# A change to a kernel

A Trainium2 kernel in raw Bass. Each change is traced through the code before it is run; then its result is given, and at the end why.

## The kernel

This version passes the check below. Parts that the changes do not touch are left out, as marked.

~~~python
import concourse.bass as bass
from concourse import mybir
from contextlib import ExitStack
B, S, D = 16, 128, 256
KC = D // 128
H, HD = 16, 16
E, TOPK = 4, 2
DFF = 1024
FC = DFF // 128
EM, HM, M = 8, 128, 512
MT = M // 128
UNITS = B * TOPK
# ... lines 13 to 17 left out
W_QKV, W_OUT, W_L1, W_L2 = 0, KC * 3 * D, KC * 4 * D, KC * 4 * D + KC * DFF
W_EXP = W_L2 + FC * D
W_ALL = E * W_EXP
WCH = W_ALL // B
W_CAUS = KC * 4 * D
# ... lines 23 to 29 left out
V_ALL = E * V_EXP
U_S12, U_S3, U_SG, U_SB, U_EG, U_EB, U_GB, U_XB = 0, 256, 512, 640, 768, 896, 1024, 1033
U_ALL = U_XB + EM
R_STAGE, R_TVEC, R_COMB = 0, 2 * TCH + 160, 2304
R_FIN = R_COMB + MT * 3 * D
# ... lines 35 to 41 stand in the diff
    ALU = mybir.AluOpType
    ACT = mybir.ActivationFunctionType
    AX = mybir.AxisListType
    ds = bass.ds
    stack = ExitStack()
    with stack:
        def sb(name, shape, dt=f32):
            return stack.enter_context(nc.sbuf_tensor(name, shape, dt))
        ps = stack.enter_context(nc.psum_tensor("ps", [128, 8, 512], f32))
        x = sb("x", [128, B * D])
# ... lines 52 to 58 stand in the diff
        gate_b = sb("gate_b", [128, E])
        ones = sb("ones", [128, 128])
        gmean = sb("gmean", [128, KC, B])
        gw = sb("gw", [128, KC, E])
# ... lines 63 to 67 left out
        qk = sb("qk", [128, 2 * D])
# ... lines 69 to 71 left out
        khm = sb("khm", [128, KC, 2, 128], bf16)
        klm = sb("klm", [128, KC, 2, 128], bf16)
# ... lines 74 to 88 left out
        xh = sb("xh", [128, KC, 128], bf16)
        xl = sb("xl", [128, KC, 128], bf16)
        h = sb("h", [128, DFF])
        hh = sb("hh", [128, FC, 128], bf16)
        hl = sb("hl", [128, FC, 128], bf16)
# ... lines 94 to 108 left out
        vc = stage[:, :, :].rearrange("p a w -> p (a w)")[:, W_CAUS:W_CAUS + 4 * D]
# ... lines 110 to 112 left out
        comb = vec[:, R_COMB:R_COMB + MT * 3 * D]
# ... lines 114 to 118 left out
        def sem(name):
            return stack.enter_context(nc.semaphore(name))
        (x_in0, x_in1, x_in2, ctx_in00, ctx_in01, ctx_in10, ctx_in11, cst_in, kst_in, mask_in, w_in0, w_in1, vec_in, b1_in, gw_in, wc_in, vc_in,
         tvec_in) = (sem(n) for n in (
# ... lines 123 to 125 left out
        cst_ready, ones_ready, vones_ready, b1_zero, b1_hi, b1_ready, w_hi_ready, w_lo_ready, wc_hi_ready, wc_ready = (
            sem(n) for n in ("cst_ready", "ones_ready", "vones_ready", "b1_zero", "b1_hi", "b1_ready", "w_hi_ready",
                             "w_lo_ready", "wc_hi_ready", "wc_ready"))
        (a_stats, a_var, a_veps, a_rstd, a_q, a_T, a_hi, a_split, a_s, a_m01, a_neg, a_sm, a_sn, a_max, a_bias,
         a_p, a_pT, a_pTs, a_pv, a_rsum, a_keep, a_x, a_gstats, a_gvar, a_gveps, a_grstd, a_g, a_gm, a_gmean) = (
            sem("a_" + n) for n in ("stats", "var", "veps", "rstd", "q", "T", "hi", "split", "s", "m01", "neg", "sm",
                                    "sn", "max", "bias", "p", "pT", "pTs", "pv", "rsum", "keep", "x", "gstats", "gvar",
                                    "gveps", "grstd", "g", "gm", "gmean"))
        g_prod, g_log, g_fill, g_dve, g_exp, g_ready = (
            sem("g_" + n) for n in ("prod", "log", "fill", "dve", "exp", "ready"))
        (y_stats, y_var, y_veps, y_rstd, y_ready, yT_psum, yT_hi, yT_ready) = (
            sem("y_" + n) for n in ("stats", "var", "veps", "rstd", "ready", "T_psum", "T_hi", "T_ready"))
        (qk_psum, v_psum, qk_sb, v_sb, qkT_psum, qkT_hi, qk_split, s_psum, m_max, m_hi, m_split, mT_psum, mT_sb, st_psum,
         pT_a, pT_b, oT_psum, oT_sb, o_row, o_rsum, o_sb, oo_psum, oo_hi, oo_split, proj_psum, ybo_ready) = (
            sem(n) for n in ("qk_psum", "v_psum", "qk_sb", "v_sb", "qkT_psum", "qkT_hi", "qk_split", "s_psum", "m_max", "m_hi",
                             "m_split", "mT_psum", "mT_sb", "st_psum", "pT_a", "pT_b", "oT_psum", "oT_sb", "o_row",
                             "o_rsum", "o_sb", "oo_psum", "oo_hi", "oo_split", "proj_psum", "ybo_ready"))
# ... lines 143 to 159 stand in the diff
        d_xT, d_xhi, d_xsplit, d_gl, d_gb, d_ge, d_sel, d_diff, d_we, d_oT, d_oTs = (
            a_T, a_hi, a_split, a_s, a_bias, a_p, a_max, a_keep, a_pTs, a_pT, a_m01)
        d_bc, d_ohb, d_xm, d_h, d_e, d_var, d_veps, d_rstd, d_gn, d_gg, d_z, d_zT, d_zhi, d_zsplit, d_zm, d_o, d_fin = (
            a_pv, a_neg, a_gm, a_x, a_rsum, a_var, a_veps, a_rstd, a_q, a_g, a_sm, a_sn, a_gstats, a_gvar, a_grstd,
            a_gmean, a_gveps)
        C1, D1 = UNITS + 1, B + 1
# ... lines 166 to 178 left out
        ohb = w_hi[:, free:free + MT * EM * 128].rearrange("p (t e k) -> p t e k", t=MT, k=128)
        free += MT * EM * 128
        xm = w_hi[:, free:free + 2 * EM * 2 * KC * 128].rearrange("p (a e c k) -> p a e c k", a=2, e=EM, k=128)
        free += 2 * EM * 2 * KC * 128
        zm = w_hi[:, free:free + 2 * EM * 2 * 128].rearrange("p (a e c k) -> p a e c k", a=2, e=EM, k=128)
        xT = w_lo[:, T_ALL:T_ALL + MT * 2 * KC * 128].rearrange("p (t c k) -> p t c k", t=MT, k=128)
        zT = w_lo[:, T_ALL + 2048:T_ALL + 2560].rearrange("p (a c k) -> p a c k", a=2, k=128)
        ident = cst[:, C_ID:C_ID + 128]
        mask_eo = [cst[:, C_ME:C_ME + 1], cst[:, C_MO:C_MO + 1]]
        att = ps[:, 0:4, :].rearrange("p g (s k) -> p g s k", k=128)
        selb = kst[:, K_SEL:K_SEL + 512].rearrange("p (s k) -> p s k", k=128)
        causb = kst[:, K_CS:K_CS + 256].rearrange("p (s k) -> p s k", k=128)
# ... lines 191 to 197 stand in the diff
        yca_hi, yca_lo = (ycT_hi, hh), (ycT_lo, hl)
        block = stack.enter_context(nc.Block())
        @block.sync
        def _(sp):
# ... lines 202 to 206 left out
            sp.dma_start(mask_i, mask_d.broadcast_to([128, B * S])).then_inc(mask_in, 16)
# ... lines 208 to 211 left out
            sp.dma_start(kraw, kst_d).then_inc(kst_in, 16)
            sp.dma_start(x[:, 4 * D:], x_d[:, 4 * D:]).then_inc(x_in2, 16)
            sp.dma_start(idx_i[:, 0, :], ib_d).then_inc(idx_in, 16)
# ... lines 215 to 222 stand in the diff
                             vec_d[:, ds(e * V_EXP, V_EXP)].broadcast_to([128, V_EXP])).then_inc(vec_in, 16)
            def next_of_pair(i, parity, with_ctx):
                for j in range(2):
                    sp.wait_ge(w_lo_ready, i * 2 + (j + 1))
                    sp.dma_start(stage[:, j, :], w_d[:, ds(i * (2 * WCH) + (2 + j) * WCH, WCH)]).then_inc(
                        w_in1 if j else w_in0, 16)
                    if with_ctx:
                        sp.wait_ge(a_x, i * 2 + (j + 1))
                        sp.dma_start(ctx_a[parity][j], ctx_d[:, ds(i * (2 * D) + (4 + j) * D, D)]).then_inc(
                            ctx_in[parity][j], 16)
            assert E == PAIRS // 2
# ... lines 234 to 237 left out
            bias_rows(E - 1)
# ... lines 239 to 242 left out
            sp.dma_start(vc, vc_d.broadcast_to([128, 4 * D])).then_inc(vc_in, 16)
            sp.wait_ge(a_x, B)
            sp.dma_start(ctxc[:, :], ctx_d[:, 0:D]).then_inc(c_ctx, 16)
            sp.wait_ge(yT_psum, B + 1)
            sp.dma_start(ctxc[:, :], ctx_d[:, D:2 * D]).then_inc(c_ctx, 16)
            sp.wait_ge(yT_psum, B + 2)
            sp.dma_start(ctxc[:, :], ctx_d[:, 2 * D:3 * D]).then_inc(c_ctx, 16)
            sp.wait_ge(y2_ready, UNITS)
            sp.dma_start(tstage[:, 0, :], tw_d[:, 0:TCH]).then_inc(tw_in0, 16)
            sp.dma_start(tstage[:, 1, :], tw_d[:, TCH:2 * TCH]).then_inc(tw_in1, 16)
            sp.dma_start(tvec, tvec_d.broadcast_to([128, U_ALL])).then_inc(tvec_in, 16)
            sp.dma_start(tg[:, :, :], tg_d).then_inc(tg_in, 16)
            sp.dma_start(row_i[:, 0, :], ibr_d.broadcast_to([128, M])).then_inc(row_in, 16)
            sp.dma_start(row_i[:, 1, :], itr_d.broadcast_to([128, M])).then_inc(row_in, 16)
            sp.dma_start(pos, pos_d.broadcast_to([128, M])).then_inc(row_in, 16)
            def next_weights(c, j):
                sp.wait_ge(tw_lo, c - 1)
                sp.dma_start(tstage[:, j, :], tw_d[:, ds(c * TCH, TCH)]).then_inc(tw_in1 if j else tw_in0, 16)
            def next_context(b):
                sp.wait_ge(yT_psum, b + B)
                sp.dma_start(ctxc[:, :], ctx_d[:, ds(b * D, D)]).then_inc(c_ctx, 16)
            def put_tokens(b):
                sp.wait_ge(s_y, b + C1)
                sp.dma_start(comb_d[ds(b * S, S), 0:D], x[:, ds(b * D, D)]).then_inc(s_comb, 16)
                sp.dma_start(comb_d[ds(b * S, S), D:2 * D], t1[:, :]).then_inc(s_comb, 16)
            def put_shared(b):
                sp.wait_ge(s_sum, b + C1)
                sp.dma_start(shared_d[ds(b * S, S), :], acc[:, :]).then_inc(s_shared, 16)
                sp.dma_start(out[ds(b * S, S), :], fin[:, :]).then_inc(s_out, 16)
# ... lines 272 to 295 left out
            sp.wait_ge(s_shared, 16 * (B + 1))
            sp.wait_ge(s_out, 16 * (B + 1))
            sp.wait_ge(d_out, 16 * MT)
        @block.tensor
        def _(pe):
            mm = nc.tensor.matmul
            def transposed(src, bank, c0, n):
                for j in range(n):
                    last = nc.tensor.transpose(ps[:, bank, c0 + 128 * j:c0 + 128 * (j + 1)], src(j), ident)
                return last
            def split_products(dst, lhs_hi, lhs_lo, rhs_hi, rhs_lo, chunks, first=True, final=True):
                for j in range(chunks):
                    mm(dst, lhs_hi(j), rhs_hi(j), start=(first and j == 0), stop=False)
                    mm(dst, lhs_lo(j), rhs_hi(j), start=False, stop=False)
                    last = mm(dst, lhs_hi(j), rhs_lo(j), start=False, stop=(final and j == chunks - 1))
# ... lines 311 to 313 left out
            def gate_means(i):
                for j in range(2):
                    pe.wait_ge(a_g, i * 2 + (j + 1))
                    for c in range(KC):
                        last = mm(ps[:, 4 * j + 3, c:c + 1], tg2[j][:, 128 * c:128 * c + 128], ones[:, 0:1],
                                  start=True, stop=True)
                    last.then_inc(a_gm, 1)
            def pair(i, parity, gate, turn):
                n = [i * 2 + (j + 1) for j in range(2)]
                ctx = ctx_a[parity]
                for j in range(2):
# ... lines 325 to 327 left out
                    transposed(lambda c: ctx[j][:, 128 * c:128 * c + 128], 4 * j, 256, KC).then_inc(a_T, 1)
# ... lines 329 to 338 left out
                for j in range(2):
                    pe.wait_ge(a_pTs, n[j])
                    if gate is not None:
                        pe.wait_ge(a_gmean, gate * 2 + (j + 1))
# ... lines 343 to 351 left out
            for c in range(KC):
                last = mm(ps[:, 5, 0:B * E], ones[:, :], gprod[:, c, :, :].rearrange("p b e -> p (b e)"),
                          start=(c == 0), stop=(c == KC - 1))
            last.then_inc(g_log, 1)
            def dense(bank, count):
                for _ in range(count):
                    mm(ps[:, bank, :], identb[:, :], kst[:, 0:512], start=True, stop=True)
            def prep(k, with_ctx, bank=4):
                pe.wait_ge(y_ready, k + 1)
                last = transposed(lambda c: y[:, 128 * c:128 * c + 128], bank, 0, KC)
                if with_ctx:
                    pe.wait_ge(c_ctx, (k - (B - 1)) * 16)
                    last = transposed(lambda c: ctxc[:, 128 * c:128 * c + 128], bank, 256, KC)
                last.then_inc(yT_psum, 1)
            def w_of(base, wh, wl, off, stride, width):
# ... lines 367 to 372 stand in the diff
                j, part = i // 3, i % 3
                if base is None:
                    kind, c = j // KC, j % KC
                    src = c if kind == 0 else KC + c
                    dst = ps[:, 5, 0:D] if kind == 2 else ps[:, 4, D * kind:D * kind + D]
                    off, width, wh, wl = W_QKV + kind * D + c * 3 * D, D, wc_hi, wc_lo
                else:
                    kind, c = (0 if j < KC else 2), j % KC
                    src = c
                    dst = ps[:, 5, 0:D] if kind == 2 else ps[:, 4, :]
                    off, width, wh, wl = base + (W_QKV + kind * D + c * 3 * D), (D if kind == 2 else 2 * D), w_hi, w_lo
# ... lines 384 to 386 left out
                rhs = (wh, wh, wl)[part][:, ds(off, width)]
                ins = mm(dst, lhs, rhs, start=(c == 0 and part == 0), stop=(c == KC - 1 and part == 2))
# ... lines 389 to 392 left out
            def qk_transposes(n):
                pe.wait_ge(qk_sb, n + 1)
                transposed(lambda c: qk[:, 128 * c:128 * c + 128], 4, 0, 2 * KC).then_inc(qkT_psum, 1)
            def scores(n, causal):
# ... lines 397 to 401 left out
                for c in range(KC):
                    for g in range(4):
                        r = slice(32 * g, 32 * g + 32)
                        last = mm(att[:, g, 2 * c:2 * c + 2, :], qh[r, c, :], khm[r, c, :, :],
                                  start=not causal, stop=(not causal or c == KC - 1))
                last.then_inc(s_psum, 1)
# ... lines 408 to 411 left out
            def scores_T(n, causal):
# ... lines 413 to 418 left out
                for c in range(KC):
                    for s in range(2):
                        terms = ((khm, qh), (khm, ql), (klm, qh), (None, None))
                        for k, (kt, qt) in enumerate(terms):
                            for g in range(4):
# ... lines 424 to 427 left out
                                last = mm(att[:, g, 2 * c + s, :], lhs, rhs, start=(not causal and k == 0), stop=stop)
                            if 4 * (2 * c + s) + k == 15:
                                last.then_inc(st_psum, 1)
            def values(n, bank):
                pe.wait_ge(v_sb, n + 1)
                for g in range(4):
# ... lines 434 to 437 left out
                    for c in range(KC):
                        for s in range(2):
                            hd = head(g, c, s)
                            a, j = hd // 4, hd % 4
                            last = mm(ps[32 * j:32 * j + 32, bank, 128 * a:128 * a + 128], v[:, hd, :],
                                      pT[:, 4 * g + 2 * c + s, :], start=True, stop=True)
                last.then_inc(oT_psum, 1)
# ... lines 445 to 452 left out
            def out_proj(n, base):
                pe.wait_ge(oo_split, n + 1)
                w = w_of(0, wc_hi, wc_lo, W_OUT, D, D) if base is None else w_of(base, w_hi, w_lo, W_OUT, D, D)
                split_products(ps[:, 5, 0:D], lambda c: ooh[:, c, :], lambda c: ool[:, c, :], *w,
                               KC).then_inc(proj_psum, 1)
            def x1_transposes(n):
                pe.wait_ge(x1_ready, n + 1)
                transposed(lambda c: x1[:, 128 * c:128 * c + 128], 6, 0, KC).then_inc(x1T_psum, 1)
            def hidden(n, half, base, e):
                if half == 0:
# ... lines 463 to 485 stand in the diff
                if j0 == 4:
                    pe.wait_ge(hl_b, n + 1)
                last = split_products(ps[:, 7, 0:D], lambda j: hh[:, j0 + j, :], lambda j: hl[:, j0 + j, :],
                                      lambda j: w_hi[:, ds(base + (W_L2 + (j0 + j) * D), D)],
                                      lambda j: w_lo[:, ds(base + (W_L2 + (j0 + j) * D), D)],
                                      j1 - j0, first=(j0 == 0), final=(j1 == FC))
                if j1 == FC:
                    last.then_inc(ff_psum, 1)
            def expert(u):
                return pe.value_load(chosen[0:1, ds(u, 1)], min_val=0, max_val=E - 1)
# ... lines 496 to 505 left out
            def block(u, j, k, place, next_k, causal_n=False, causal_m=False):
# ... lines 507 to 509 left out
                if f is not None:
                    place(j - 1)
                if not causal_n:
                    place(j)
# ... lines 514 to 521 stand in the diff
                if f is not None:
                    hidden(f, 0, *place(j - 1))
                qk_transposes(m)
                values(n, 0)
# ... lines 526 to 534 stand in the diff
                o_transposes(n, m)
                scores(m, causal_m)
                if f is not None:
                    second(f, 0, 4, place(j - 1)[0])
# ... lines 539 to 544 left out
                    dense(6, 2)
                shift_transpose(m)
                if f is not None:
                    dense(6, 1)
# ... lines 549 to 555 stand in the diff
            place = places(u)
            for i in range(PROJ_QKV):
                projection(0, 0, place(0)[0], i)
            qk_transposes(0)
# ... lines 560 to 574 left out
            def sh_transposes(f):
                pe.wait_ge(s_y, f + C1)
                transposed(lambda c: t1[:, 128 * c:128 * c + 128], 7, 0, KC).then_inc(s_yT, 1)
            def sh_hidden(f):
                pe.wait_ge(s_ysplit, f + C1)
                split_products(ps[:, 7, 256:256 + 2 * HM], lambda c: xh[:, c, :], lambda c: xl[:, c, :],
                               *w_of(0, w_hi, w_lo, T_S12, 2 * HM, 2 * HM), KC).then_inc(s_h, 1)
            def sh_z(g):
                pe.wait_ge(s_z, g + C1)
                transposed(lambda c: h[:, 512:512 + HM], 6, 256, 1).then_inc(s_zT, 1)
            def sh_out(g):
                pe.wait_ge(s_zsplit, g + C1)
                split_products(ps[:, 6, 0:D], lambda c: hh[:, 0, :], lambda c: hl[:, 0, :],
                               *w_of(0, w_hi, w_lo, T_S3, D, D), 1).then_inc(s_o, 1)
            def block_c(b, parts, first_weights=False):
# ... lines 590 to 599 left out
                if "att" in parts:
                    if "sh2" in parts and not (isinstance(b, int) and b == 2):
                        pe.wait_ge(s_sh, b + (C1 - 3))
                    values(n, 6)
                if "sh1" in parts:
                    if first_weights:
                        pe.wait_ge(tw_lo, 2)
                        pe.wait_ge(tw_hi, 2)
# ... lines 608 to 615 left out
                if "next" in parts and "sh1" in parts:
                    pe.wait_ge(s_hb, b + (C1 - 1))
# ... lines 618 to 644 left out
            for t in range(MT):
                last = transposed(lambda c: comb[:, t * 3 * D + D + 128 * c:t * 3 * D + D + 128 * c + 128], 4 + t // 2,
# ... lines 647 to 650 left out
            for t in range(MT):
                pe.wait_ge(d_xsplit, D1 + t // 2)
                last = split_products(ps[:, 3, 16 * t:16 * t + EM + 1], lambda c: xT[:, t, c, :],
                                      lambda c: xT[:, t, KC + c, :], lambda c: tg_h[:, c, :], lambda c: tg_l[:, c, :], KC)
            last.then_inc(d_gl, 1)
            dense(0, 0)
            pe.wait_ge(d_sel, D1)
            for t in range(MT):
                last = nc.tensor.transpose(ps[0:EM, 4, 128 * t:128 * t + 128], dg[:, 7, t, 0:EM], ident)
            last.then_inc(d_oT, 1)
            pe.wait_ge(d_oTs, D1 + 1)
            pe.wait_ge(tb_in, 16)
            def choice(t):
                if t > 0:
                    pe.wait_ge(d_ohb, D1 + t - 1)
                for e in range(EM):
                    last = mm(ps[:, 6 + e // 4, 128 * (e % 4):128 * (e % 4) + 128],
                              identb[0:EM, e:e + 1].broadcast_to([EM, 128]), ohTb[:, 128 * t:128 * t + 128],
                              start=True, stop=True)
                last.then_inc(d_bc, 1)
            def chosen_products(dst, bias, t, masked, chunks, w0, stride):
                mm(dst, ohT[:, 128 * t:128 * t + 128], bias, start=True, stop=False)
                for e in range(EM):
                    for c in range(chunks):
# ... lines 675 to 677 left out
                        last = mm(dst, masked[:, e, c, :], w_lo[:, w], start=False, stop=(e == EM - 1 and c == chunks - 1))
# ... lines 679 to 698 left out
        def _(act):
            A = nc.scalar.activation
            def copy(dst, src):
                return nc.scalar.copy(dst, src)
            act.wait_ge(cst_in, 16)
            copy(identb[:, :], ident)
            def pair(i):
                n = [i * 2 + (j + 1) for j in range(2)]
                for j in range(2):
                    act.wait_ge(a_T, n[j])
                    copy(yca_hi[j][:, 0:4, :], ps[:, 4 * j, :].rearrange("p (c k) -> p c k", k=128)).then_inc(a_hi, 1)
                act.wait_ge(w_in0, i * 16 + 16)
                copy(w_hi[:, ds(i * (2 * WCH), WCH)], stage[:, 0, :]).then_inc(w_hi_ready, 1)
                for j in range(2):
                    act.wait_ge(a_bias, n[j])
                    A(ta[j][:, 0:128], ta[j][:, 128:256], ACT.Exp, bias=mx[:, 8 * j + 1:8 * j + 2], scale=SCALE_A,
                      accum_out=mx[:, 8 * j + 2:8 * j + 3]).then_inc(a_p, 1)
                for j in range(2):
                    act.wait_ge(a_pT, n[j])
                    copy(h[:, 512 + 128 * j:640 + 128 * j], ps[:, 4 * j + 2, 0:128]).then_inc(a_pTs, 1)
                act.wait_ge(w_in1, i * 16 + 16)
                copy(w_hi[:, ds(i * (2 * WCH) + WCH, WCH)], stage[:, 1, :]).then_inc(w_hi_ready, 1)
            pair(0)
            act.wait_ge(kst_in, 16)
            copy(kst[:, :], kraw).then_inc(cst_ready, 1)
# ... lines 724 to 732 stand in the diff
            act.wait_ge(g_dve, 2)
            A(gl[:, 2, :], gl[:, 1, :], ACT.Exp).then_inc(g_exp, 1)
            def prep(k, n, bank=4):
                act.wait_ge(yT_psum, k + 1)
                copy(ycT_hi[:, 0:n, :], ps[:, bank, 0:128 * n].rearrange("p (c k) -> p c k", k=128)).then_inc(yT_hi, 1)
            def qk_hi(n):
                act.wait_ge(qkT_psum, n + 1)
                copy(qh[:, :, :], ps[:, 4, 0:D].rearrange("p (c k) -> p c k", k=128))
                kk = ps[:, 4, D:2 * D].rearrange("p (c k) -> p c k", k=128)
                for s in range(2):
                    last = A(khm[:, :, s, :], kk, ACT.Copy, scale=mask_eo[s])
                last.then_inc(qkT_hi, 1)
            def shift(n):
                act.wait_ge(mT_psum, n + 1)
                copy(mT[:, :], ps[:, 4, 0:64].bitcast(bf16)).then_inc(mT_sb, 1)
            def exps(n):
                act.wait_ge(st_psum, n + 1)
                for a, done in ((0, pT_a), (1, pT_b)):
                    A(pT[:, 8 * a:8 * a + 8, :].rearrange("p h q -> p (h q)"),
                      ps[:, 2 * a:2 * a + 2, :].rearrange("p g k -> p (g k)"), ACT.Exp, scale=SCALE_H).then_inc(done, 1)
            def o_evict(n, bank=0):
                act.wait_ge(oT_psum, n + 1)
                copy(oT[:, :, :], ps[:, bank, :].rearrange("p (a q) -> p a q", q=128)).then_inc(oT_sb, 1)
            def oo(n):
                act.wait_ge(oo_psum, n + 1)
                copy(ooh[:, :, :], ps[:, 5, D:2 * D].rearrange("p (c k) -> p c k", k=128)).then_inc(oo_hi, 1)
            def x1_hi(n):
                act.wait_ge(x1T_psum, n + 1)
# ... lines 761 to 771 stand in the diff
                exps(n)
                if f is not None:
                    relu(f, 0)
                if m is not None:
                    qk_hi(m)
# ... lines 777 to 788 stand in the diff
            qk_hi(0)
            shift(0)
            block(0, 1, None, 1)
# ... lines 792 to 798 left out
            def tw(c, turn, j):
                act.wait_ge(tw_in1 if j else tw_in0, turn * 16)
                copy(w_hi[:, ds(c * TCH, TCH)], tstage[:, j, :]).then_inc(tw_hi, 1)
            def sh_y(f):
                act.wait_ge(s_yT, f + C1)
                copy(xh[:, :, :], ps[:, 7, 0:D].rearrange("p (c k) -> p c k", k=128)).then_inc(s_yhi, 1)
            def sh_e(f):
                act.wait_ge(s_hb, f + C1)
                A(de[:, 0:HM], h[:, 0:HM], ACT.Exp, scale=-1.0).then_inc(s_e, 1)
            def sh_zhi(g):
                act.wait_ge(s_zT, g + C1)
                copy(hh[:, 0, :], ps[:, 6, 256:256 + HM]).then_inc(s_zhi, 1)
# ... lines 811 to 841 left out
            copy(tg_h[:, :, :], tg[:, :, :]).then_inc(tg_hi, 1)
# ... lines 843 to 847 left out
            A(dg[:, 1, :, :], dg[:, 0, :, :], ACT.Exp, scale=-1.0).then_inc(d_ge, 1)
            act.wait_ge(d_oT, D1)
            copy(ohTb, ps[0:EM, 4, :]).then_inc(d_oTs, 1)
            copy(ohT, ps[0:EM, 4, :]).then_inc(d_oTs, 1)
            act.wait_ge(d_diff, D1)
            A(dsm[:, 4, :], dsm[:, 3, :], ACT.Exp, scale=-1.0).then_inc(d_we, 1)
            def choice(t):
                act.wait_ge(d_bc, D1 + t)
                copy(ohb[:, t, :, :], ps[:, 6:8, :].rearrange("p a (e k) -> p (a e) k", k=128)).then_inc(d_ohb, 1)
# ... lines 857 to 867 left out
        def _(dve):
            tt, ts, stt, cp = (nc.vector.tensor_tensor, nc.vector.tensor_scalar, nc.vector.scalar_tensor_tensor,
# ... lines 870 to 908 left out
            def pair(i, gate, following):
                n = [i * 2 + (j + 1) for j in range(2)]
                xb = tokens_of(i)
                for j in range(2):
                    dve.wait_ge(a_hi, n[j])
                    tt(yca_lo[j][:, 0:4, :], ps[:, 4 * j, :].rearrange("p (c k) -> p c k", k=128),
                       yca_hi[j][:, 0:4, :], ALU.subtract).then_inc(a_split, 1)
# ... lines 916 to 942 left out
                for j in range(2):
                    dve.wait_ge(a_keep, n[j])
                    dve.wait_ge(a_pv, n[j])
                    stt(xb[j], ps[:, 4 * j + 3, 0:D], mx[:, 8 * j + 4:8 * j + 5], xb[j], ALU.mult, ALU.add).then_inc(a_x, 1)
# ... lines 947 to 967 left out
            for c in range(KC):
                last = tt(gprod[:, c, :, :], gmean[:, c, :].rearrange("p (b o) -> p b o", o=1).broadcast_to([128, B, E]),
                          gw[:, c:c + 1, :].broadcast_to([128, B, E]), ALU.mult)
# ... lines 971 to 980 stand in the diff
            dve.wait_ge(g_log, 1)
            def be(k):
                return gl[:, k, :].rearrange("p (b e) -> p b e", e=E)
            def per_b(k):
                return gs[:, k, :].rearrange("p (b o) -> p b o", o=1).broadcast_to([128, B, E])
            def const_e(c0):
                return cst[:, c0:c0 + E].rearrange("p (o e) -> p o e", o=1).broadcast_to([128, B, E])
            gb = gate_b[:, :].rearrange("p (o e) -> p o e", o=1).broadcast_to([128, B, E])
            nc.vector.tensor_tensor(be(0), ps[:, 5, 0:B * E].rearrange("p (b e) -> p b e", e=E), gb, ALU.add).then_inc(g_fill, 1)
            dve.wait_ge(g_fill, 1)
            g_link(nc.vector.tensor_reduce(gs[:, 0, :], be(0), AX.X, ALU.max))
            g_link(tt(be(1), be(0), per_b(0), ALU.subtract))
# ... lines 993 to 1017 left out
            dve.wait_ge(vec_in, 16 * E)
# ... lines 1019 to 1026 left out
            def y_low(k, n, bank=4):
                dve.wait_ge(yT_hi, k + 1)
                tt(ycT_lo[:, 0:n, :], ps[:, bank, 0:128 * n].rearrange("p (c k) -> p c k", k=128), ycT_hi[:, 0:n, :],
                   ALU.subtract).then_inc(yT_ready, 1)
            def bias_qk(n, t, base):
                dve.wait_ge(qk_psum, n + 1)
                tt(qk[:, :], ps[:, 4, :], t[:, ds(base + V_QKV, 2 * D)], ALU.add).then_inc(qk_sb, 1)
            def bias_v(n, t, base):
# ... lines 1035 to 1037 left out
                tt(v[:, :, 0:HD], ps[:, 5, 0:D].rearrange("p (h d) -> p h d", d=HD),
                   t[:, ds(base + (V_QKV + 2 * D), D)].rearrange("p (h d) -> p h d", d=HD), ALU.add).then_inc(v_sb, 1)
            def qk_low(n):
# ... lines 1041 to 1043 left out
                for s in range(2):
                    last = stt(klm[:, :, s, :], kk, mask_eo[s], khm[:, :, s, :], ALU.mult, ALU.subtract)
                last.then_inc(qk_split, 1)
            def maxima(n):
# ... lines 1048 to 1054 left out
                tt(mtile[:, :, 1, :], many, mtile[:, :, 0, :], ALU.subtract).then_inc(m_split, 1)
            def o_norm(n, bank=1):
# ... lines 1057 to 1060 left out
                tt(o[:, :].rearrange("p (h d) -> p h d", d=HD), rows[:, :, 0:HD],
                   o_rs[:, :].rearrange("p (h o) -> p h o", o=1).broadcast_to([128, H, HD]), ALU.mult).then_inc(o_sb, 1)
            def o_low(n):
                dve.wait_ge(oo_hi, n + 1)
                tt(ool[:, :, :], ps[:, 5, D:2 * D].rearrange("p (c k) -> p c k", k=128), ooh[:, :, :],
                   ALU.subtract).then_inc(oo_split, 1)
            def sum1(n, slot):
# ... lines 1068 to 1071 left out
                stats(t1[:, :], 1, n, l1_stats, l1_var)
            def norm1(n):
                dve.wait_ge(l1_rstd, n + 1)
                if not isinstance(n, int) or n > 0:
                    dve.wait_ge(x1b_ready, n)
                normalized(x1[:, :], t1[:, :], 1).then_inc(l1_xn, 1)
            def x1_low(n):
                dve.wait_ge(x1T_hi, n + 1)
                tt(xl[:, :, :], ps[:, 6, 0:D].rearrange("p (c k) -> p c k", k=128), xh[:, :, :],
# ... lines 1081 to 1088 stand in the diff
                tt(t2[:, :], ps[:, 7, 0:D], x1b[:, :], ALU.add).then_inc(res2, 1)
                dve.wait_ge(res2, n + 1)
                stats(t2[:, :], 2, n, l2_stats, l2_var)
            def norm2(n):
                dve.wait_ge(l2_rstd, n + 1)
                normalized(y2[:, :], t2[:, :], 2).then_inc(l2_xn, 1)
            def add_expert(n, xb):
                dve.wait_ge(y2_ready, n + 1)
                stt(xb, y2[:, :], gate_w[:, ds(n, 1)], xb, ALU.mult, ALU.add).then_inc(x_acc, 1)
            def expert(u):
                return dve.value_load(chosen[0:1, ds(u, 1)], min_val=0, max_val=E - 1)
            def at(b):
                return x[:, ds(b * D, D)]
            def block(n, slot, m, f, add, next_k, next_x, causal_m=False):
                vm = (vc, 0) if causal_m else (vec, expert(m) * V_EXP)
# ... lines 1104 to 1131 left out
            def x3(n, b):
                dve.wait_ge(proj_psum, n + 1)
                dve.wait_ge(ybo_ready, n + 1)
                tt(at(b), ps[:, 5, 0:D], ybo[:, 0, :], ALU.add).then_inc(res1, 1)
                dve.wait_ge(res1, n + 1)
                stats(at(b), 1, n, s_stats, s_var)
            def sh_y(b):
                dve.wait_ge(s_rstd, b + C1)
                if not isinstance(b, int) or b > 0:
                    dve.wait_ge(s_comb, b * 32)
                normalized(t1[:, :], at(b), 1).then_inc(s_y, 1)
            def sh_low(f):
                dve.wait_ge(s_yhi, f + C1)
                tt(xl[:, :, :], ps[:, 7, 0:D].rearrange("p (c k) -> p c k", k=128), xh[:, :, :],
                   ALU.subtract).then_inc(s_ysplit, 1)
            def sh_bias(f):
                dve.wait_ge(s_h, f + C1)
                tt(h[:, 0:2 * HM], ps[:, 7, 256:256 + 2 * HM], tvec[:, U_S12:U_S12 + 2 * HM], ALU.add).then_inc(s_hb, 1)
            def sh_gated(f):
                dve.wait_ge(s_e, f + C1)
                ts(de[:, HM:2 * HM], de[:, 0:HM], 1.0, None, ALU.add).then_inc(s_e1, 1)
                dve.wait_ge(s_e1, f + C1)
                nc.vector.reciprocal(de[:, 0:HM], de[:, HM:2 * HM]).then_inc(s_r, 1)
                dve.wait_ge(s_r, f + C1)
# ... lines 1156 to 1162 stand in the diff
                normalized(h[:, 2 * HM:3 * HM], h[:, 3 * HM:4 * HM], 2).then_inc(s_gn, 1)
            def sh_zlow(g):
                dve.wait_ge(s_zhi, g + C1)
                tt(hl[:, 0, :], ps[:, 6, 256:256 + HM], hh[:, 0, :], ALU.subtract).then_inc(s_zsplit, 1)
            def sh_sum(g):
                dve.wait_ge(s_o, g + C1)
                dve.wait_ge(s_shared, g * 16 + 16)
                tt(acc[:, :], ps[:, 6, 0:D], tvec[:, U_S3:U_S3 + D], ALU.add).then_inc(s_sh, 1)
            def block_c(b, parts):
                n = b + UNITS
                if "prep" in parts:
                    y_stats_of(at(b + 2), b + (B + 2))
                if "next" in parts:
                    bias_qk(n + 1, vc, 0)
# ... lines 1177 to 1321 left out
            def final(t):
                shared = (t2, acc)[t % 2]
# ... lines 1324 to 1351 left out
        def _(pool):
# ... lines 1353 to 1386 left out
            def at(b):
# ... lines 1388 to 1456 left out
            def sh_sum(g):
                pool.wait_ge(s_sh, g + C1)
                pool.wait_ge(s_out, g * 16 + 16)
                tt(fin[:, :], acc[:, :], at(g), ALU.add).then_inc(s_sum, 1)
# ... lines 1461 to 1488 left out
            pool.wait_ge(s_comb, 16 * 2 * B)
# ... lines 1490 to 1493 left out
            pool.wait_ge(s_shared, 16 * (B + 1))
# ... lines 1495 to 1505 left out
            pool.wait_ge(s_out, 16 * (B + 1))
# ... lines 1507 to 1512 left out
def _consts(np):
    p = np.arange(128)
    c = np.zeros((128, C_ALL), np.float32)
    c[:, C_ID:C_ID + 128] = np.eye(128)
    c[:, C_ME] = (p % 32) < 16
    c[:, C_MO] = (p % 32) >= 16
    c[:, C_RNK4:C_RNK4 + E] = [4, 3, 2, 1]
    c[:, C_ID4:C_ID4 + E] = [0, 1, 2, 3]
    c[:, C_RNK8:C_RNK8 + EM] = [8, 7, 6, 5, 4, 3, 2, 1]
    c[:, C_M:C_M + MT] = p[:, None] + 128 * np.arange(MT)[None, :]
    c[:, C_HALF] = -0.5
    c[:, C_EPS] = EPS
    k = np.zeros((128, K_ALL), np.float32)
    for s in range(4):
# ... lines 1527 to 1534 stand in the diff
    return np.concatenate([w[128 * c:128 * (c + 1)] for c in range(n)], axis=1)
def kernel(**inputs):
    import numpy as np
    import concourse.bacc as bacc
    from concourse.bass_utils import run_bass_kernel_spmd
    a = {k: np.asarray(v) for k, v in inputs.items()}
    f0 = {k[7:]: v for k, v in a.items() if k.startswith("L0_ffn_")}
    at = {k[9:]: v for k, v in a.items() if k.startswith("L1_xattn_")}
    f1 = {k[7:]: v for k, v in a.items() if k.startswith("L1_ffn_")}
    tokens = lambda t: np.ascontiguousarray(t.transpose(1, 0, 2).reshape(S, B * D))
    cat = np.concatenate
    w = cat([cat([_chunks(np, f0["in_proj_w"][e].T), _chunks(np, f0["out_proj_w"][e].T),
                  _chunks(np, f0["lin1_w"][e].T), _chunks(np, f0["lin2_w"][e].T)], axis=1) for e in range(E)], axis=1)
    wc = cat([_chunks(np, cat([at["Wq"], at["Wk"], at["Wv"]]).T), _chunks(np, at["Wo"].T)], axis=1)
# ... lines 1549 to 1554 stand in the diff
    tvec = cat([f1["sb1"], f1["sb2"], f1["sb3"], f1["s_ln_g"], f1["s_ln_b"], f1["sel_ln_g"], f1["sel_ln_b"],
                f1["sg_b"], f1["eg_b"], f1["exp_bias"]])[None, :]
    tg = cat([f1["sg_w"], f1["eg_w"]]).T.reshape(KC, 128, EM + 1).transpose(1, 0, 2)
    tb = cat([f1["eb1"], f1["eb2"], f1["eb3"]], axis=1)
# ... lines 1559 to 1565 stand in the diff
        "ibr": f1["index_b"][None, :], "itr": f1["index_t"][None, :], "cst": cst, "kst": kst, "pos": pos,
    }
    arrays = {f"in_{k}": np.ascontiguousarray(v) for k, v in arrays.items()}
    nc = bacc.Bacc("TRN2", target_bir_lowering=False, num_devices=1)
    args = [nc.dram_tensor(k, v.shape, mybir.dt.from_np(v.dtype), kind="ExternalInput").ap() for k, v in arrays.items()]
    out = nc.dram_tensor("out", (B * S, D), mybir.dt.float32, kind="ExternalOutput").ap()
    comb = nc.dram_tensor("comb", (B * S, 2 * D), mybir.dt.float32, kind="Internal").ap()
    shared = nc.dram_tensor("shared", (B * S, D), mybir.dt.float32, kind="Internal").ap()
    encoder_kernel(nc, *args, out, comb, shared)
    r = run_bass_kernel_spmd(nc, [arrays], core_ids=[0])
    return np.asarray(r.results[0]["out"]).reshape(B, S, D)
~~~

## The check

Each version is built for the chip and then run in the instruction-level simulator with its race detector on. The run must end, and the outputs must be finite and agree with the reference within bounds. A version can fail by a data race, a semaphore race, a deadlock, NaN or inf, wrong values, a read of memory that it has not written, or a refusal by the build. The simulator fills memory that was never written with NaN and refuses most reads of bytes that still belong to an earlier tile. The race detector takes semaphore waits and drains, with what follows from them, as order. Queue order serves between TensorE's matmuls and transposes, except in the row-tile case below; on another engine it does not order a compute instruction's write after an earlier compute instruction's read, whatever the distance. It also counts as data races, when nothing orders them, two engines on one PSUM bank and 32-partition quadrant, reads included; two matmuls from different row tiles of one tiling mode into one bank and quadrant; and two Pool instructions in which different Q7 cores both read or both write the same 16 partitions, the cores being counted from each operand's start partition. A wait on an engine's compute instruction covers its earlier compute instructions. Most reads of SBUF or PSUM bytes last written under another tensor's name are refused, padding included.

## Change 1, to the kernel above

~~~diff
--- before.py
+++ after.py
@@ -35,7 +35,10 @@
 C_ID, C_ME, C_MO, C_RNK4, C_ID4, C_RNK8, C_M, C_HALF, C_EPS = 0, 128, 129, 130, 134, 138, 146, 150, 151
 C_ALL = 152
 K_SEL, K_CS, K_CT, K_ROW = 0, 512, 640, 768
-K_ALL = K_ROW + E * 128
+NROW = E + 1
+K_ALL = K_ROW + NROW
+B_QK = DFF
+B_ALL = DFF + 2 * D
 def encoder_kernel(nc, x_d, ctx_d, mask_d, w_d, wc_d, vec_d, vc_d, b1_d, gw_d, gb_d, tw_d, tvec_d, tg_d, tb_d,
                    ib_d, it_d, ibr_d, itr_d, cst_d, kst_d, pos_d, out, comb_d, shared_d):
     f32, bf16, i32 = mybir.dt.float32, mybir.dt.bfloat16, mybir.dt.int32
@@ -52,7 +55,7 @@
         w_hi = sb("w_hi", [128, W_ALL], bf16)
         w_lo = sb("w_lo", [128, W_ALL], bf16)
         vec = sb("vec", [128, V_ALL])
-        b1hl = sb("b1hl", [64, DFF], bf16)
+        b1hl = sb("b1hl", [128, B_ALL], bf16)
         cst = sb("cst", [128, C_ALL])
         identb = sb("identb", [128, 128], bf16)
         kst = sb("kst", [128, K_ALL], bf16)
@@ -143,17 +146,17 @@
         (res1, l1_stats, l1_var, l1_veps, l1_rstd, l1_xn, l1_g, x1_ready, x1b_ready) = (
             sem(n) for n in ("res1", "l1_stats", "l1_var", "l1_veps", "l1_rstd", "l1_xn", "l1_g", "x1_ready",
                              "x1b_ready"))
-        (x1T_psum, x1T_hi, x1T_split, h_a, h_b, h_sb_a, h_sb_b, hT_a, hT_b, hh_a, hh_b, hl_a, hl_b, ff_psum,
+        (x1T_psum, x1T_hi, x1T_split, h_a, h_b, hh_a, hh_b, hl_a, hl_b, ff_psum,
          res2, l2_stats, l2_var, l2_veps, l2_rstd, l2_xn, l2_g, y2_ready, x_acc) = (
-            sem(n) for n in ("x1T_psum", "x1T_hi", "x1T_split", "h_a", "h_b", "h_sb_a", "h_sb_b", "hT_a", "hT_b",
+            sem(n) for n in ("x1T_psum", "x1T_hi", "x1T_split", "h_a", "h_b",
                              "hh_a", "hh_b", "hl_a", "hl_b", "ff_psum", "res2", "l2_stats", "l2_var", "l2_veps",
                              "l2_rstd", "l2_xn", "l2_g", "y2_ready", "x_acc"))
-        c_ctx, tw_in0, tw_in1, tw_hi, tw_lo, s_comb, s_shared, s_out = (
-            sem("c_" + n) for n in ("ctx", "tw_in0", "tw_in1", "tw_hi", "tw_lo", "comb", "shared", "out"))
+        c_ctx, tw_in0, tw_in1, tw_hi, tw_lo, s_comb, s_shared, s_out, s_gate = (
+            sem("c_" + n) for n in ("ctx", "tw_in0", "tw_in1", "tw_hi", "tw_lo", "comb", "shared", "out", "gate"))
         s_stats, s_var, s_veps, s_rstd, s_y, s_yT, s_yhi, s_ysplit, s_h, s_hb, s_e, s_e1, s_r, s_a = (
-            l1_stats, l1_var, l1_veps, l1_rstd, l1_xn, x1T_psum, x1T_hi, x1T_split, h_a, h_sb_a, h_b, h_sb_b, l1_g, hT_a)
+            l1_stats, l1_var, l1_veps, l1_rstd, l1_xn, x1T_psum, x1T_hi, x1T_split, h_a, hl_b, h_b, x1b_ready, l1_g, x_acc)
         s_g, s_gst, s_gvar, s_gveps, s_grs, s_gn, s_gg, s_z, s_zT, s_zhi, s_zsplit, s_o, s_sh, s_sum = (
-            hT_b, l2_stats, l2_var, l2_veps, l2_rstd, l2_xn, l2_g, y2_ready, hh_b, hh_a, hl_a, ff_psum, res2, x1_ready)
+            s_gate, l2_stats, l2_var, l2_veps, l2_rstd, l2_xn, l2_g, y2_ready, hh_b, hh_a, hl_a, ff_psum, res2, x1_ready)
         tg_in, tb_in, idx_in, row_in, tg_hi, tg_split, d_gidx, d_sidx, d_idx, d_gather, d_gshared, d_chain, d_out = (
             sem("d_" + n) for n in ("tg_in", "tb_in", "idx_in", "row_in", "tg_hi", "tg_split", "gidx", "sidx", "idx", "gather", "gshared",
                                     "chain", "out"))
@@ -191,7 +194,9 @@
         halves = cst[:, C_HALF:C_HALF + 1]
         def head(g, c, s):
             return 8 * c + 2 * g + s
-        b1f = [v[0:E, :, :].rearrange("p h k -> p (h k)"), qk[0:E, :]]
+        b1f = [(0, 512, v[0:NROW, :, :].rearrange("p h k -> p (h k)")), (512, 512, qk[0:NROW, :]),
+               (B_QK, D, khm[0:NROW, :, :, :].rearrange("p c s k -> p (c s k)").bitcast(f32)),
+               (B_QK + D, D, klm[0:NROW, :, :, :].rearrange("p c s k -> p (c s k)").bitcast(f32))]
         ya, ta, tb2, tg2 = (y, y2), (t1, o), (t2, ybo[:, 0, :]), (x1, x1b)
         ctx_a = ((ctxb[:, 0, :], ctxb[:, 1, :]), (ctxc[:, :], ybo[:, 1, :]))
         PAIRS = B // 2
@@ -215,8 +220,8 @@
             sp.dma_start(idx_i[:, 1, :], it_d).then_inc(idx_in, 16)
             sp.dma_start(gw[:, :, :], gw_d).then_inc(gw_in, 16)
             sp.dma_start(gate_b[:, :], gb_d.broadcast_to([128, E])).then_inc(gw_in, 16)
-            for half in range(2):
-                sp.dma_start(b1f[half], b1_d[:, 512 * half:512 * half + 512]).then_inc(b1_in, 16)
+            for c0, width, rows_f in b1f:
+                sp.dma_start(rows_f, b1_d[:, c0:c0 + width]).then_inc(b1_in, 16)
             sp.wait_ge(cst_ready, 1)
             def bias_rows(e):
                 sp.dma_start(vec[:, ds(e * V_EXP, V_EXP)],
@@ -367,6 +372,8 @@
                 return (lambda c: wh[:, ds(base + off + c * stride, width)],
                         lambda c: wl[:, ds(base + off + c * stride, width)])
             PROJ_QKV, PROJ_CAUSAL = 12, 18
+            def row_of(e):
+                return kst[:, ds(e + K_ROW, 1)].broadcast_to([128, 128])
             def projection(n, k, base, i):
                 if i == 0:
                     pe.wait_ge(yT_ready, k + 1)
@@ -463,23 +470,20 @@
                     pe.wait_ge(x1T_hi, n + 1)
                     if not isinstance(n, int) or n > 0:
                         pe.wait_ge(res2, n)
-                dst = ps[:, 7 - half, :]
-                def w(t, c):
-                    return t[:, ds(base + (W_L1 + 512 * half) + c * DFF, 512)]
-                mm(dst, kst[0:64, ds(e * 128 + K_ROW, 128)], b1hl[:, 512 * half:512 * half + 512],
-                   start=True, stop=False)
-                for c in range(KC):
-                    mm(dst, xh[:, c, :], w(w_hi, c), start=False, stop=False)
-                    mm(dst, xh[:, c, :], w(w_lo, c), start=False, stop=False)
+                def w(t, c, j):
+                    return t[:, ds(base + (W_L1 + 512 * half + 128 * j + c * DFF), 128)]
+                def dst(j):
+                    return ps[:, 7 - half, 128 * j:128 * j + 128]
                 if half == 0:
                     pe.wait_ge(x1T_split, n + 1)
-                for c in range(KC):
-                    last = mm(dst, xl[:, c, :], w(w_hi, c), start=False, stop=(c == KC - 1))
+                for j in range(4):
+                    b0 = 512 * half + 128 * j
+                    mm(dst(j), b1hl[:, b0:b0 + 128], row_of(e), start=True, stop=False)
+                    for c in range(KC):
+                        mm(dst(j), w(w_hi, c, j), xh[:, c, :], start=False, stop=False)
+                        mm(dst(j), w(w_hi, c, j), xl[:, c, :], start=False, stop=False)
+                        last = mm(dst(j), w(w_lo, c, j), xh[:, c, :], start=False, stop=(c == KC - 1))
                 last.then_inc(h_b if half else h_a, 1)
-            def hidden_T(n, half):
-                pe.wait_ge(h_sb_b if half else h_sb_a, n + 1)
-                transposed(lambda j: h[:, 512 * half + 128 * j:512 * half + 128 * j + 128], 7 - half, 0,
-                           4).then_inc(hT_b if half else hT_a, 1)
             def second(n, j0, j1, base):
                 if j0 == 0:
                     pe.wait_ge(hl_a, n + 1)
@@ -514,8 +518,8 @@
                 scores_T(n, causal_n)
                 for i in range(PROJ_QKV):
                     projection(m, k, m_base, i)
-                if f is not None:
-                    x1_transposes(f)
+                    if f is not None and i == 5:
+                        x1_transposes(f)
                 if causal_m:
                     for i in range(PROJ_QKV, PROJ_CAUSAL):
                         projection(m, k, None, i)
@@ -526,9 +530,6 @@
                 if f is not None:
                     hidden(f, 1, *place(j - 1))
                 o_rows(n, 1)
-                if f is not None:
-                    hidden_T(f, 0)
-                    hidden_T(f, 1)
                 if next_k is not None:
                     pe.wait_ge(qk_split, m + 1)
                     prep(next_k, isinstance(next_k, int) and next_k >= B)
@@ -549,7 +550,7 @@
             pe.wait_ge(g_ready, 1)
             pe.wait_ge(w_lo_ready, B)
             pe.wait_ge(w_hi_ready, B)
-            pe.wait_ge(b1_ready, 2)
+            pe.wait_ge(b1_ready, 4)
             pe.wait_ge(vones_ready, 2)
             prep(0, False)
             u = [0, 1, 2]
@@ -724,9 +725,10 @@
             with act.Fori(1, PAIRS) as i:
                 pair(i)
             act.wait_ge(b1_zero, 1)
-            act.wait_ge(b1_in, 32)
-            copy(b1hl[0:E, 0:512], b1f[0])
-            copy(b1hl[0:E, 512:1024], b1f[1]).then_inc(b1_hi, 1)
+            act.wait_ge(b1_in, 16 * 4)
+            for c0, width, rows_f in b1f:
+                last = copy(b1hl[0:NROW, c0:c0 + width], rows_f)
+            last.then_inc(b1_hi, 1)
             act.wait_ge(wc_in, 16)
             act.wait_ge(w_lo_ready, B)
             copy(wc_hi, wc_raw).then_inc(wc_hi_ready, 1)
@@ -761,11 +763,8 @@
                 copy(xh[:, :, :], ps[:, 6, 0:D].rearrange("p (c k) -> p c k", k=128)).then_inc(x1T_hi, 1)
             def relu(n, half):
                 act.wait_ge(h_b if half else h_a, n + 1)
-                A(h[:, 512 * half:512 * half + 512], ps[:, 7 - half, :], ACT.Relu).then_inc(h_sb_b if half else h_sb_a, 1)
-            def h_hi(n, half):
-                act.wait_ge(hT_b if half else hT_a, n + 1)
-                copy(hh[:, 4 * half:4 * half + 4, :], ps[:, 7 - half, :].rearrange("p (c k) -> p c k", k=128)).then_inc(
-                    hh_b if half else hh_a, 1)
+                A(hh[:, 4 * half:4 * half + 4, :], ps[:, 7 - half, :].rearrange("p (c k) -> p c k", k=128),
+                  ACT.Relu).then_inc(hh_b if half else hh_a, 1)
             def block(n, m, f, next_k, tiles=KC):
                 if f is not None:
                     x1_hi(f)
@@ -777,12 +776,9 @@
                 o_evict(n)
                 if f is not None:
                     relu(f, 1)
-                    h_hi(f, 0)
                 if next_k is not None:
                     prep(next_k, tiles)
                 oo(n)
-                if f is not None:
-                    h_hi(f, 1)
                 if m is not None:
                     shift(m)
             prep(0, KC)
@@ -971,10 +967,10 @@
             last.then_inc(g_prod, 1)
             nc.vector.memset(b1hl[:, :], 0.0).then_inc(b1_zero, 1)
             dve.wait_ge(b1_hi, 1)
-            for half in range(2):
-                tt(b1hl[32:32 + E, 512 * half:512 * half + 512], b1f[half], b1hl[0:E, 512 * half:512 * half + 512],
+            for c0, width, rows_f in b1f:
+                tt(b1hl[32:32 + NROW, c0:c0 + width], rows_f, b1hl[0:NROW, c0:c0 + width],
                    ALU.subtract).then_inc(b1_ready, 1)
-            dve.wait_ge(b1_ready, 2)
+            dve.wait_ge(b1_ready, 4)
             nc.vector.memset(v[:, :, :], 0.0).then_inc(vones_ready, 1)
             dve.wait_ge(vones_ready, 1)
             nc.vector.memset(v[:, :, HD:HD + 1], 1.0).then_inc(vones_ready, 1)
@@ -1081,8 +1077,8 @@
                    ALU.subtract).then_inc(x1T_split, 1)
             def h_low(n, half):
                 dve.wait_ge(hh_b if half else hh_a, n + 1)
-                tt(hl[:, 4 * half:4 * half + 4, :], ps[:, 7 - half, :].rearrange("p (c k) -> p c k", k=128),
-                   hh[:, 4 * half:4 * half + 4, :], ALU.subtract).then_inc(hl_b if half else hl_a, 1)
+                stt(hl[:, 4 * half:4 * half + 4, :], ps[:, 7 - half, :].rearrange("p (c k) -> p c k", k=128), 0.0,
+                    hh[:, 4 * half:4 * half + 4, :], ALU.max, ALU.subtract).then_inc(hl_b if half else hl_a, 1)
             def sum2(n):
                 dve.wait_ge(ff_psum, n + 1)
                 dve.wait_ge(x1b_ready, n + 1)
@@ -1156,7 +1152,7 @@
                 tt(h[:, 2 * HM:3 * HM], h[:, 0:HM], de[:, 0:HM], ALU.mult).then_inc(s_a, 1)
                 dve.wait_ge(s_a, f + C1)
                 tt(h[:, 3 * HM:4 * HM], h[:, 2 * HM:3 * HM], h[:, HM:2 * HM], ALU.mult).then_inc(s_g, 1)
-                dve.wait_ge(s_g, f + C1)
+                dve.wait_ge(s_g, f + 1)
                 stats(h[:, 3 * HM:4 * HM], 2, f + UNITS, s_gst, s_gvar)
             def sh_gnorm(f):
                 dve.wait_ge(s_grs, f + C1)
@@ -1527,8 +1523,8 @@
         k[:, K_SEL + 128 * s:K_SEL + 128 * (s + 1)] = ((p % 16) == 4 * (p // 32) + s)[:, None]
     k[:, K_CS:K_CS + 128] = np.where(p[None, :] > p[:, None], -1e30, 0)
     k[:, K_CT:K_CT + 128] = np.where(p[:, None] > p[None, :], -1e30, 0)
-    for e in range(E):
-        k[[e, 32 + e], K_ROW + 128 * e:K_ROW + 128 * (e + 1)] = 1
+    for e in range(NROW):
+        k[[e, 32 + e], K_ROW + e] = 1
     return c, k, np.arange(M, dtype=np.float32)[None, :]
 def _chunks(np, w):
     n = w.shape[0] // 128
@@ -1549,6 +1545,8 @@
     vec = cat([cat([f0["in_proj_b"][e], f0["out_proj_b"][e], f0["lin2_b"][e], f0["ln1_w"][e], f0["ln1_b"][e],
                     f0["ln2_w"][e], f0["ln2_b"][e]]) for e in range(E)])[None, :]
     vc = cat([at["bq"], at["bk"], at["bv"], at["bo"]])[None, :]
+    b1 = cat([cat([f0["lin1_b"], f0["in_proj_b"][:, :2 * D]], axis=1),
+              cat([np.zeros(DFF, np.float32), at["bq"], at["bk"]])[None, :]])
     e12 = cat([cat([f1["ew1"][e], f1["ew2"][e]]).T for e in range(EM)], axis=1)
     tw = cat([_chunks(np, cat([f1["sw1"], f1["sw2"]]).T), _chunks(np, f1["sw3"].T), _chunks(np, e12),
               cat([f1["ew3"][e].T for e in range(EM)], axis=1)], axis=1)
@@ -1559,7 +1557,7 @@
     cst, kst, pos = _consts(np)
     arrays = {
         "x": tokens(a["x"]), "ctx": tokens(a["ctx_1024"]), "mask": a["mask_Bx1xS2_ik1"].reshape(1, B * S),
-        "w": w, "wc": wc, "vec": vec, "vc": vc, "b1": f0["lin1_b"],
+        "w": w, "wc": wc, "vec": vec, "vc": vc, "b1": b1,
         "gw": f0["gate_w"].T.reshape(KC, 128, E).transpose(1, 0, 2), "gb": f0["gate_b"][None, :],
         "tw": tw, "tvec": tvec, "tg": tg, "tb": tb,
         "ib": f1["index_b"].reshape(MT, 128).T, "it": f1["index_t"].reshape(MT, 128).T,
~~~

### Trace

1. Hunks in order.
   - Constants: `NROW = 5`, `K_ALL` 1280 → 773, `B_QK = 1024`, `B_ALL = 1536`.
   - `b1hl` [64,1024] → [128,1536].
   - Semaphores: `h_sb_a/b` and `hT_a/b` go, `s_gate` arrives. `s_hb`→`hl_b`, `s_e1`→`x1b_ready`, `s_a`→`x_acc`, `s_g`→`s_gate`.
   - `b1f`: four entries over `v`, `qk`, `khm`, `klm`. SP loops four DMAs.
   - PE: `row_of` added. `hidden` writes its result transposed in four 128-column pieces of bank 7 or 6. `hidden_T` goes. `x1_transposes` moves to after projection `i == 5`. `b1_ready` wait is 4.
   - ACT: four copies, `relu` straight into `hh`, `h_hi` gone.
   - DVE: four subtracts, `h_low` with max, `s_g` wait `f + 1`.
   - Host: one-column row selectors, new `b1`.

2. Bias staging shapes. `v` and `qk` carry 512 fp32 columns as before. `khm[0:5]` flattens to 512 bf16, which bitcasts to 256 fp32 = D; `klm` is alike. Columns 0:512, 512:1024, 1024:1280 and 1280:1536 cover `B_ALL`. Host `b1`: [4,1024] beside [4,512], plus one row 1024+256+256, so [5,1536]. The DMAs match and no cast occurs. Increments total 64, and ACT waits `16 * 4`.

3. Staging order. ACT waits `b1_zero`, then copies rows 0:5; `b1_hi` on the last copy covers the earlier three. DVE waits `b1_hi`, writes rows 32:37 with four increments, and waits 4 before `memset(v)`. Both DVE inputs start at partition 0. Could `qk_hi` overwrite `khm` while DVE still reads its fp32 form? PE waits `b1_ready` 4 before `prep(0)`, and `qk_hi` follows `qkT_psum` from PE. `qk_low` follows on DVE through `qkT_hi`. `bias_qk` writing `qk` sits behind `qk_psum`, itself after that wait. The visible first-phase aliases (`ta`, `tb2`, `tg2`, `ctx_a`, `yca_hi`) use neither `khm` nor `klm`; some lines of `pair` are left out.

4. Space. `b1hl` grows by 1024 bytes per partition, and `kst` shrinks from 2560 to 1546, by 1014. Growth is about 10 bytes plus rounding. The total cannot be formed.

5. Bias product. `mm(dst(j), b1hl[:, b0:b0 + 128], row_of(e), start=True...)`: K = 128, output is hidden unit by token. Column `K_ROW + e` of `kst` is 1 at rows e and 32+e, else 0. The result is hi + lo for expert e on every token. All 128 rows of `b1hl` were zeroed, so no NaN meets a zero. `kst` is wholly copied from `kraw`. The step-0 moving operand is bf16 and 2-byte aligned. A runtime offset on a stationary operand already stood in the old `kst[0:64, ds(...)]`.

6. Weight products. `w(w_hi, c, j)` is [128 inputs, 128 hidden], at 512·half + 128·j + c·1024; for half 1, j 3, c 1 the last column is 2047, inside KC·DFF. The three terms are hi·hi, hi·lo and lo·hi, as before. Does `start=True` for j = 1 damage j = 0 in the same bank? The Trainium skill's PSUM page says that it clears the bank's written bits, not its data. Piece 0 has already had its last product, so nothing is added to it afterwards.

7. Bank lifetimes. Bank 7: PE waits `res2` n, writes, signals `h_a`; ACT reads into `hh`; DVE waits `hh_a`, reads, signals `hl_a`; `second` waits `hl_a` before rewriting. Bank 6: `x1T` is read by ACT and DVE, and `x1T_split` is now waited before every half-0 product, so half 1 may overwrite. Its readers end at `hl_b`, waited for j0 == 4. The `dense(6, 2)` call stands after lines that are left out; in the old code DVE's half-1 read of bank 6 also ended at `hl_b`, so whatever ordered that read before the call still does. No bank-6 write is printed between `hidden(f, 1)` and `second(f, 0, 4)`.

8. Values after the transposition is dropped. `relu` writes hh[:, 4·half + j, token], the layout the old transpose gave. `stt(hl, ps, 0.0, hh, ALU.max, ALU.subtract)` gives max(ps, 0) − hh, by the operand order of the other `stt` calls. One PSUM tensor input and one SBUF input are legal on VectorE. `second` uses both as stationary, unchanged.

9. Write-after-read on `hh`, `hl`. `relu(n, 0)` waits `h_a` = n+1. PE issued `second(n−1)` earlier, and a wait covers the engine's earlier instructions. DVE gets the same order through `hh_a`. The removed `h_sb` waits guarded only the `h` buffer and the rewriting of the banks, neither of which remains.

10. The moved `x1_transposes`. For an expert base, i = 0..5 are the query/key products into bank 4, and i = 6..11 the value products into bank 5; the transposes go to bank 6, so no group is disturbed. Can the wait on `x1_ready` block the remaining projections in a cycle? `x1` comes from `out_proj(f)` of an earlier block, then `sum1`, `norm1` and a gain. A cycle needs DVE to wait for `v_psum` of m before `norm1(f)`; for a causal m, waiting for `qk_psum` would do it too, since i = 5 completes only the query part. DVE lines 1104 to 1131 are left out, so the order is not printed. ACT's block opens with `x1_hi(f)` and is served earlier by the move. `prep`, no longer behind `hidden_T`, still waits `qk_split`. This remains the main residual risk.

11. Semaphore reuse. C1 = 33. `hl_b` gets one increment per unit (32), then `sh_bias(0)` makes 33 = `f + C1`; PE's `s_hb` at `b + (C1 - 1)` is consistent. `x1b_ready` is waited at n+1 in `sum2`, so DVE has seen 32 before `sh_gated` adds 33. `x_acc` comes once per unit from DVE and then from DVE again, so its increments lie in one queue; the place of `add_expert(31)` is left out, yet SP starts the shared weights only after `y2_ready` 32. Is `f + 1` a slip among `f + C1`? `s_gate` is new and starts at 0; f = 0 raises it to 1, f = 15 to 16. The lone different offset is right.

12. `h` loses its ReLU writer. In the shared phase `sh_bias` writes 0:256 before `sh_e` and `sh_gated` read them; 256:512 are likewise written by DVE before use; `sh_z` reads 512:640 after `s_z`, whose producer is left out.

13. Weighing. No printed line leads to a race or wrong values. The riskiest new access is the transposed `hidden` sharing one bank among four groups, closed by their sequential order; the moved `x1_transposes` carries the remaining doubt, a deadlock if DVE's unseen order opposes it. The forecast is a pass.

Verdict before the run: it passes the check (chance of passing: 83 in 100).

### Result

The version passed the check. It also gave the right result on a Trainium2 chip.

## Why change 1 passed

A near version deadlocked:

~~~text
DeadlockException: Deadlock detected!
simulate(): machine quiescent with 22 timeline(s) still parked — deadlock:
  core 0 I-194: parked on SemWait { wait: SyncWait { sync_type: semaphore, id: 202, ant_name: Some("l1_xn"), wait_mode: sem_ge_imm, wait_value: Some(34), wait_reg: None }, receive_overhead_ns: 0 }
  core 0 I-3891: parked on SemWait { wait: SyncWait { sync_type: semaphore, id: 211, ant_name: Some("h_sb_a"), wait_mode: sem_ge_imm, wait_value: Some(33), wait_reg: None }, receive_overhead_ns: 29 }
[cut]
~~~

From that version to this one:

~~~diff
--- before.py
+++ after.py
@@ -147,15 +147,15 @@
             sem(n) for n in ("res1", "l1_stats", "l1_var", "l1_veps", "l1_rstd", "l1_xn", "l1_g", "x1_ready",
                              "x1b_ready"))
-        (x1T_psum, x1T_hi, x1T_split, h_a, h_b, h_sb_a, h_sb_b, hT_a, hT_b, hh_a, hh_b, hl_a, hl_b, ff_psum,
+        (x1T_psum, x1T_hi, x1T_split, h_a, h_b, hh_a, hh_b, hl_a, hl_b, ff_psum,
          res2, l2_stats, l2_var, l2_veps, l2_rstd, l2_xn, l2_g, y2_ready, x_acc) = (
-            sem(n) for n in ("x1T_psum", "x1T_hi", "x1T_split", "h_a", "h_b", "h_sb_a", "h_sb_b", "hT_a", "hT_b",
+            sem(n) for n in ("x1T_psum", "x1T_hi", "x1T_split", "h_a", "h_b",
                              "hh_a", "hh_b", "hl_a", "hl_b", "ff_psum", "res2", "l2_stats", "l2_var", "l2_veps",
                              "l2_rstd", "l2_xn", "l2_g", "y2_ready", "x_acc"))
-        c_ctx, tw_in0, tw_in1, tw_hi, tw_lo, s_comb, s_shared, s_out = (
-            sem("c_" + n) for n in ("ctx", "tw_in0", "tw_in1", "tw_hi", "tw_lo", "comb", "shared", "out"))
+        c_ctx, tw_in0, tw_in1, tw_hi, tw_lo, s_comb, s_shared, s_out, s_gate = (
+            sem("c_" + n) for n in ("ctx", "tw_in0", "tw_in1", "tw_hi", "tw_lo", "comb", "shared", "out", "gate"))
         s_stats, s_var, s_veps, s_rstd, s_y, s_yT, s_yhi, s_ysplit, s_h, s_hb, s_e, s_e1, s_r, s_a = (
-            l1_stats, l1_var, l1_veps, l1_rstd, l1_xn, x1T_psum, x1T_hi, x1T_split, h_a, h_sb_a, h_b, h_sb_b, l1_g, hT_a)
+            l1_stats, l1_var, l1_veps, l1_rstd, l1_xn, x1T_psum, x1T_hi, x1T_split, h_a, hl_b, h_b, x1b_ready, l1_g, x_acc)
         s_g, s_gst, s_gvar, s_gveps, s_grs, s_gn, s_gg, s_z, s_zT, s_zhi, s_zsplit, s_o, s_sh, s_sum = (
-            hT_b, l2_stats, l2_var, l2_veps, l2_rstd, l2_xn, l2_g, y2_ready, hh_b, hh_a, hl_a, ff_psum, res2, x1_ready)
+            s_gate, l2_stats, l2_var, l2_veps, l2_rstd, l2_xn, l2_g, y2_ready, hh_b, hh_a, hl_a, ff_psum, res2, x1_ready)
         tg_in, tb_in, idx_in, row_in, tg_hi, tg_split, d_gidx, d_sidx, d_idx, d_gather, d_gshared, d_chain, d_out = (
             sem("d_" + n) for n in ("tg_in", "tb_in", "idx_in", "row_in", "tg_hi", "tg_split", "gidx", "sidx", "idx", "gather", "gshared",
@@ -1153,5 +1153,5 @@
                 dve.wait_ge(s_a, f + C1)
                 tt(h[:, 3 * HM:4 * HM], h[:, 2 * HM:3 * HM], h[:, HM:2 * HM], ALU.mult).then_inc(s_g, 1)
-                dve.wait_ge(s_g, f + C1)
+                dve.wait_ge(s_g, f + 1)
                 stats(h[:, 3 * HM:4 * HM], 2, f + UNITS, s_gst, s_gvar)
             def sh_gnorm(f):
~~~

The easiest place to break was the reuse of semaphores as aliases in the shared phase. The rule comes from the code: a wait at `f + C1`, with `C1 = UNITS + 1` = 33, is met at f = 0 only if the 32 expert units have already raised that semaphore once each.

In the near version `s_hb` was `h_sb_a`, `s_e1` was `h_sb_b`, `s_a` was `hT_a` and `s_g` was `hT_b`. Their per-unit increments sat in the old `relu`, which bumped `h_sb_a`/`h_sb_b`, and in `hidden_T`, which bumped `hT_a`/`hT_b`. The change removes both sources. Such a semaphore starts the shared phase at 0, so `sh_bias(0)` raises `h_sb_a` to 1 only. The message shows a wait on `h_sb_a` for 33 parked; the wait on `l1_xn` for 34 is likely a shared-phase waiter held up behind it.

This version moves three aliases to semaphores still raised once per unit: `s_hb` to `hl_b` (in `h_low`), `s_e1` to `x1b_ready` (its per-unit producer is left out; `sum2` waits for n + 1) and `s_a` to `x_acc` (in `add_expert`). `s_g` takes the fresh `s_gate`, which starts at 0, and its wait is matched: `dve.wait_ge(s_g, f + 1)`. The kernel before the change was protected by the increments in `relu` and `hidden_T`.

The trace in hindsight. The forecast was right. Step 11 decided it: `hl_b` reaches 32 before `sh_bias(0)` makes 33, and `s_gate` starting at 0 fits `f + 1`. Step 10 called the moved `x1_transposes` the main residual risk because DVE lines are left out; the pass settles that no deadlock arises there. Step 13 kept its remaining doubt there, while the near version broke at the semaphore counts that step 11 had checked. Steps 3, 4, 7, 11 and 12 rested partly on left-out lines: the aliases in `pair`, the space total, the place of `dense(6, 2)`, the place of `add_expert(31)` and the producer of `s_z`. The result settles these for the simulator.

To carry over. When a change removes instructions that increment a semaphore, list every alias of it in later phases and recount each wait whose offset assumes those increments; a fresh semaphore needs its own offset.
